# A change to a kernel

A Trainium2 kernel in raw Bass. Each change is traced through the code before it is run; then its result is given, and at the end why.

## The inputs

From the reference program:

~~~python
kernel_name = 'mk_decoder_postln_d1_seqx_r8_ba1f30'
~~~

The reference program's inputs, by name, type and shape:

~~~text
x: float32 [32, 64, 512]
ctx_4096: float32 [32, 64, 512]
L0_attn_q_codes: int32 [512, 4096]
L0_attn_q_scales: float32 [4, 4096]
L0_attn_k_codes: int32 [512, 1024]
L0_attn_k_scales: float32 [4, 1024]
L0_attn_v_codes: int32 [512, 1024]
L0_attn_v_scales: float32 [4, 1024]
L0_attn_o_codes: int32 [4096, 512]
L0_attn_o_scales: float32 [32, 512]
L0_ffn_Wg: float32 [1376, 512]
L0_ffn_Wu: float32 [1376, 512]
L0_ffn_Wd: float32 [512, 1376]
L0_ffn_ag: float32 [1376]
L0_ffn_au: float32 [1376]
L0_ffn_ad: float32 [512]
~~~

## The kernel

This version passes the check below. Parts that the changes do not touch are left out, as marked.

~~~python
import numpy as np
from contextlib import ExitStack
import concourse.bass as bass
from concourse import mybir
F32 = mybir.dt.float32
F16 = mybir.dt.float16
BF16 = mybir.dt.bfloat16
I32 = mybir.dt.int32
ALU = mybir.AluOpType
ACT = mybir.ActivationFunctionType
AX = mybir.AxisListType
P = 128
BATCH, SEQ, HID = 32, 64, 512
NH, NKV, HD = 32, 8, 128
REP = NH // NKV
TOK = BATCH * SEQ
TILES = TOK // P
KC = HID // P
QKV = (REP + 2) * HD
ROT = (REP + 1) * HD
GROUP_W = KC * QKV + REP * HID
CHUNK = 640
# ... lines 23 to 28 stand in the diff
FFN_W = 2 * KC * INTER + IC * HID
FCH = UNITS // STEP - TILES // STEP
WSCALE = 64.0
EPS = 1e-5
def in_range(n, lo, hi):
    return not isinstance(n, int) or lo <= n < hi
def last(end, step):
    return end - step + 1
def above(n, count):
    return not isinstance(n, int) or count > 0
def attention(nc, keep, x_nat, x_t, w_codes, w_scales, cos_d, sin_d, mask_d, ident_d, ffn_d):
    acc, xth, xtl, ffn_w, ident = keep["acc"], keep["xth"], keep["xtl"], keep["ffn_w"], keep["ident"]
    with ExitStack() as ctx:
        def sb(name, shape, dt):
            return ctx.enter_context(nc.sbuf_tensor(name, shape, dt))
        def pb(name, cols):
            return ctx.enter_context(nc.psum_tensor(name, [P, cols], F32))
        def sem(name):
            return ctx.enter_context(nc.semaphore(name))
        wh = sb("wh", [P, 2 * GROUP_W], F16)
        wl = sb("wl", [P, 2 * GROUP_W], F16)
        codes = sb("codes", [P, 2, CHUNK], I32)
# ... lines 51 to 57 stand in the diff
        mask = sb("mask", [P, REP * P], BF16)
        identb = sb("identb", [P, P], BF16)
# ... lines 60 to 77 left out
        ps_s = pb("ps_s", 512)
        ps_p = pb("ps_p", 512)
# ... lines 80 to 86 stand in the diff
        consts = sem("consts")
        xth_ready, xtl_ready = sem("xth_ready"), sem("xtl_ready")
        w32_ready, wh_ready, wl_ready = sem("w32_ready"), sem("wh_ready"), sem("wl_ready")
        ffn_ready = sem("ffn_ready")
# ... lines 91 to 99 left out
        acc_added = sem("acc_added")
# ... lines 101 to 106 left out
        def _(sp):
# ... lines 108 to 116 left out
            for dst, src in ((cos, cos_d), (sin, sin_d), (mask32, mask_d), (ident, ident_d)):
                sp.dma_start(dst[:], src).then_inc(const_in, 16)
            sp.dma_start(acc[:], x_nat.rearrange("t p f -> p t f")).then_inc(x_in, 16)
            with sp.Fori(2, last(NKV * NCHUNK, 2), 2) as c:
                load_chunk(c, 0)
# ... lines 122 to 131 stand in the diff
                        pool.wait_ge(ffn_ready, load_ffn)
                    pool.dma_start(ffn32[:], ffn_d[bass.ds(load_ffn, 1), :, :].rearrange("a p f -> p (a f)")
                                   ).then_inc(ffn_in, 16)
                if in_range(n, 1, UNITS + 1):
                    pool.wait_ge(inv_ready, n)
                    if above(n, n - 1):
                        pool.wait_ge(p_t, n - 1)
                    nc.gpsimd.tensor_tensor(
                        probn[:], prob[:],
                        inv[:, 1 - par, :].unsqueeze(2).to_broadcast([P, REP, P]),
                        ALU.mult).then_inc(prob_ready, 1)
                if in_range(n, 0, UNITS):
                    pool.wait_ge(rot_parts, 2 * n + 2)
                    if above(n, n):
                        pool.wait_ge(qk_t, n)
                    nc.gpsimd.tensor_tensor(rot[:], rot_c[:], rot_s[:], ALU.add).then_inc(rotated, 1)
# ... lines 148 to 154 stand in the diff
                body(n0, False)
            slot(UNITS, 0, None)
        @block.scalar
        def _(act):
            act.wait_ge(const_in, 64)
            nc.scalar.activation(identb[:], ident[:], ACT.Copy)
            nc.scalar.activation(mask[:].rearrange("p (h k) -> p h k", h=REP),
                                 mask32[:].unsqueeze(1).to_broadcast([P, REP, P]), ACT.Copy).then_inc(consts, 1)
            def chunk_high(c, buf):
# ... lines 164 to 175 stand in the diff
                    if above(n, n - 1):
                        act.wait_ge(prob_ready, n - 1)
# ... lines 178 to 195 left out
                if in_range(n, 1, UNITS + 1):
                    act.wait_ge(pv_done, n)
                    nc.scalar.activation(oth[:, 1 - par, :], ps_o[:], ACT.Copy).then_inc(oth_ready, 1)
# ... lines 199 to 212 stand in the diff
                body(n0, False)
            slot(UNITS, 0, None, 0)
        @block.vector
        def _(dve):
            def dequantise(c, buf):
                dve.wait_ge(chunk_in[buf], c // 2 * 32 + 32)
                if above(c, c - 1):
                    dve.wait_ge(wh_ready, c - 1)
                    dve.wait_ge(wl_ready, c - 1)
                nc.vector.scalar_tensor_tensor(w32[:, buf, :], codes[:, buf, :], -8.0, scales[:, buf, :],
                                               ALU.add, ALU.mult).then_inc(w32_ready, 1)
            def chunk_low(c, buf):
                dve.wait_ge(wh_ready, c + 1)
# ... lines 226 to 243 stand in the diff
                                            AX.X, ALU.max, negate=True).then_inc(max_ready, 1)
                if chunk is not None:
                    if above(n, n):
                        dve.wait_ge(qkv_done, n)
                    if above(n, n - 2):
                        dve.wait_ge(out_done, n - 2)
# ... lines 250 to 263 stand in the diff
                        dve.wait_ge(rotated, n)
                    nc.vector.tensor_tensor(rot_c[:], ps_qkv[:, 0:ROT], cos[:], ALU.mult).then_inc(rot_parts, 1)
                    src = ps_qkv[:, 0:ROT].rearrange("p (i two) -> p two i", two=2)
# ... lines 267 to 280 left out
                if in_range(n, 1, UNITS + 1):
                    dve.wait_ge(oth_ready, n)
                    nc.vector.tensor_tensor(otl[:, 1 - par, :], ps_o[:], oth[:, 1 - par, :],
                                            ALU.subtract).then_inc(otl_ready, 1)
                if in_range(n, 0, UNITS):
                    dve.wait_ge(qkh_ready, n + 1)
# ... lines 287 to 311 stand in the diff
                            xh = xth[:, k, bass.ds(xcol(n), P)]
                            xl = xtl[:, k, bass.ds(xcol(n), P)]
                            nc.tensor.matmul(out, xh, wh[:, at], start=(k == 0), stop=False)
# ... lines 315 to 324 left out
                def project(h):
                    if not in_range(n, 2, UNITS + 2):
                        return
                    if h == 0:
                        pe.wait_ge(otl_ready, n - 1)
                        if above(n, n - 2):
                            pe.wait_ge(acc_added, n - 2)
                    w = bass.ds(wcol(n + 2 * TILES - 2, KC * QKV + h * HID), HID)
                    oh = oth[:, par, h * P:(h + 1) * P]
                    nc.tensor.matmul(ps_out[:], oh, wh[:, w], start=(h == 0), stop=False)
                    nc.tensor.matmul(ps_out[:], oh, wl[:, w], start=False, stop=False)
                    m = nc.tensor.matmul(ps_out[:], otl[:, par, h * P:(h + 1) * P], wh[:, w],
                                         start=False, stop=(h == REP - 1))
                    if h == REP - 1:
                        m.then_inc(out_done, 1)
# ... lines 340 to 360 left out
                if in_range(n, 0, UNITS):
# ... lines 362 to 374 left out
                                             stop=(h == REP - 1))
# ... lines 376 to 398 stand in the diff
        dve.wait_ge(sem_dve, n)
    v, root, r, a = (work[:, i, :] for i in range(4))
    step(nc.vector.reciprocal(r, root), count + 1)
    step(nc.vector.tensor_tensor(a, r, r, ALU.mult), count + 2)
    step(nc.vector.tensor_tensor(root, a, v, ALU.mult), count + 3)
    step(nc.vector.tensor_scalar(a, root, -0.5, 1.5, ALU.mult, ALU.add), count + 4)
    step(nc.vector.tensor_tensor(rstd[:], r, a, ALU.mult), count + 5)
    return count + 5
def normalise(nc, out, tile, meanvar, rstd, t):
    mean = meanvar[:, bass.ds(t, 1), 0:1].rearrange("p a f -> p (a f)")
    return nc.vector.tensor_scalar(out, tile, mean, rstd[:, bass.ds(t, 1)], ALU.subtract, ALU.mult)
def cross_attention(nc, keep, ctx_nat, ctx_t):
    acc, ident = keep["acc"], keep["ident"]
    SCALE = float(SEQ) ** -0.5
    VC = SEQ + 1
    FILLS = 7
    with ExitStack() as ctx:
        def sb(name, shape, dt):
            return ctx.enter_context(nc.sbuf_tensor(name, shape, dt))
        def pb(name, cols, dt=F32):
# ... lines 419 to 425 stand in the diff
        identh = sb("identh", [P, P], F16)
        ct32 = sb("ct32", [P, 2, TOK], F32)
        vth = sb("vth", [P, KC, BATCH, VC], F16)
        vtl = sb("vtl", [P, KC, BATCH, SEQ], F16)
        ctx32 = sb("ctx32", [P, 2, HID], F32)
        q_pair = sb("q_pair", [P, 4, HID], F16)
        k_pair = sb("k_pair", [P, 4, HID], F16)
        q_high = sb("q_high", [P, 4, HID], F16)
        k_low = sb("k_low", [P, 4, HID], F16)
# ... lines 435 to 446 left out
        stat = sem("stat1")
        root = sem("root1")
        ct_in = [sem("ct_in0"), sem("ct_in1")]
        vth_ready, vtl_ready = sem("vth_ready"), sem("vtl_ready")
# ... lines 451 to 454 left out
        high_ready, low_ready = sem("high_ready"), sem("low_ready")
# ... lines 456 to 458 left out
        pv_done, inv_ready, un_ready, un_t, x_added = (
            sem("pv_done1"), sem("inv_ready1"), sem("un_ready"), sem("un_t"), sem("x_added"))
        def mine(b):
            return slice(0, SEQ) if b % 2 == 0 else slice(SEQ, P)
        def other(b):
            return slice(SEQ, P) if b % 2 == 0 else slice(0, SEQ)
        block = ctx.enter_context(nc.Block())
        def run(eng, slot, first, end):
            for s in range(first, 4):
                slot(s, s % 4)
            with eng.Fori(4, last(BATCH - 4, 4), 4) as s0:
                for j in range(4):
                    slot(s0 + j, j)
            for s in range(BATCH - 4, end):
                slot(s, s % 4)
        @block.sync
        def _(sp):
            for k in range(KC):
                if k >= 2:
                    sp.wait_ge(vtl_ready, k - 1)
                sp.dma_start(ct32[:, k % 2, :], ctx_t[k, :, :]).then_inc(ct_in[k % 2], 16)
            def load(t, buf):
                if above(t, 2 * t - 2):
                    sp.wait_ge(low_ready, 2 * t - 2)
                sp.dma_start(ctx32[:, buf, :], ctx_nat[bass.ds(t, 1), :, :].rearrange("a p f -> p (a f)")
                             ).then_inc(ctx_in[buf], 16)
            load(0, 0)
            load(1, 1)
            with sp.Fori(2, last(TILES, 2), 2) as t:
                load(t, 0)
                load(t + 1, 1)
        @block.gpsimd
        def _(pool):
# ... lines 492 to 498 left out
            def slot(s, j):
                if in_range(s, 2, BATCH + 2):
                    for mc in range(KC):
                        pool.wait_ge(ph_ready, (s - 2) * KC + mc + 1)
                        nc.gpsimd.tensor_tensor(pl[:, j % 2, mc, :], e32[:, mc % 2, :], ph[:, j % 2, mc, :],
                                                ALU.subtract).then_inc(pl_ready, 1)
            run(pool, slot, 0, BATCH + 2)
# ... lines 506 to 536 stand in the diff
                        if above(c, c - 1):
                            act.wait_ge(pl_ready, c - 1)
                        nc.scalar.activation(e32[:, mc % 2, :], ps_e[mc % 2][:], ACT.Exp,
                                             scale=SCALE).then_inc(exp_ready, 1)
                        if mc == 0 and above(s, s - 3):
# ... lines 542 to 559 stand in the diff
            norm(0)
# ... lines 561 to 577 stand in the diff
                if in_range(s, 1, BATCH + 1):
                    dve.wait_ge(parts_t, s)
                    b1 = (j - 1) % 4
                    at = other(b1).start
                    nc.vector.tensor_copy(k_low[at:at + 2, b1, :], ps_n[0:2, 0:HID]).then_inc(row_ready, 1)
                if j % 2 == 1 and in_range(s, 0, BATCH - 4):
                    norm((s + 3) // 2)
                for mc in range(KC):
                    if in_range(s, 0, BATCH):
# ... lines 587 to 594 stand in the diff
                        dve.wait_ge(parts_t, s - 1)
                    nc.vector.tensor_copy(negmax_parts[:, j % 2, :, 0], negmax[:, j % 2, :]).then_inc(parts_ready, 1)
                    dve.wait_ge(parts_ready, 2 * s + 1)
                    nc.vector.tensor_tensor(negmax_parts[:, j % 2, :, 1], negmax[:, j % 2, :],
                                            negmax_parts[:, j % 2, :, 0], ALU.subtract).then_inc(parts_ready, 1)
                if j % 2 == 1 and in_range(s, 5, BATCH + 5):
                    t = (s - 5) // 2
# ... lines 602 to 607 stand in the diff
                    v = ps_v[b3 % 2][:, 0:KC * VC].rearrange("p (n c) -> p n c", n=KC)
                    nc.vector.reciprocal(inv[:, b3 % 2, :], v[:, :, SEQ]).then_inc(inv_ready, 1)
                    dve.wait_ge(inv_ready, s - 2)
                    at = SEQ * (b3 % 2)
# ... lines 612 to 617 stand in the diff
            pe.wait_ge(fills, FILLS)
            pe.wait_ge(ident_ready, 1)
            def attend(s, j, n):
# ... lines 621 to 631 left out
                for mc in range(KC):
                    full, part = out[:, n * VC:(n + 1) * VC], out[:, n * VC:n * VC + SEQ]
                    high = vth[:, mc, bass.ds(s - 3, 1), :].rearrange("p a c -> p (a c)")
# ... lines 635 to 683 left out
                attend(s, j, 3)
# ... lines 685 to 692 stand in the diff
    with ExitStack() as ctx:
        def sb(name, shape, dt):
# ... lines 695 to 729 stand in the diff
                                 ).then_inc(small_in, 16)
# ... lines 731 to 752 stand in the diff
                    act.wait_ge(gu_done, u + 1)
                    nc.scalar.activation(gate[0:r, par, :], ps_g[par][0:r, :], ACT.Silu,
# ... lines 755 to 856 stand in the diff
        def sb(name, shape, dt):
            return ctx.enter_context(nc.sbuf_tensor(name, shape, dt))
        keep = {
            "acc": sb("acc", [P, TILES, HID], F32),
            "xth": sb("xth", [P, KC, TOK], F16),
# ... lines 862 to 867 stand in the diff
        feed_forward(nc, keep, ag_d, au_d, ad_d, out_d)
# ... lines 869 to 880 left out
def pack_group(q, k, v, o):
    parts = [q.reshape(KC, -1, NKV, REP * HD), k.reshape(KC, -1, NKV, HD), v.reshape(KC, -1, NKV, HD)]
    qkv = np.concatenate(parts, axis=3).transpose(2, 1, 0, 3)
    rows = o.reshape(NKV, REP, -1, HID).transpose(0, 2, 1, 3)
# ... lines 885 to 897 left out
def kernel(x, ctx_4096, L0_attn_q_codes, L0_attn_q_scales, L0_attn_k_codes, L0_attn_k_scales,
# ... lines 899 to 919 left out
    for name, v in host.items():
        v = np.ascontiguousarray(v)
        arrays[f"in_{name}"] = v
        args[name] = nc.dram_tensor(f"in_{name}", v.shape, mybir.dt.from_np(v.dtype), kind="ExternalInput").ap()
    args["out_d"] = nc.dram_tensor("out_0", (TILES, P, HID), F32, kind="ExternalOutput").ap()
# ... lines 925 to 927 left out
~~~

## The check

Each version is built for the chip and then run in the instruction-level simulator with its race detector on. The run must end, and the outputs must be finite and agree with the reference within bounds. A version can fail by a data race, a semaphore race, a deadlock, NaN or inf, wrong values, a read of memory that it has not written, or a refusal by the build. The simulator fills memory that was never written with NaN and refuses most reads of bytes that still belong to an earlier tile.

## Change 1, to the kernel above

~~~diff
--- before.py
+++ after.py
@@ -23,6 +23,7 @@
 NCHUNK = GROUP_W // CHUNK
 UNITS = NKV * TILES
 STEP = 4
+XB = STEP * P
 INTER = 1376
 IC = -(-INTER // P)
 ILAST = INTER - (IC - 1) * P
@@ -51,7 +52,7 @@
         scales = sb("scales", [P, 2, CHUNK], F32)
         w32 = sb("w32", [P, 2, CHUNK], F32)
         ffn32 = sb("ffn32", [P, CHUNK], F32)
-        xt32 = sb("xt32", [P, TOK], F32)
+        xt32 = sb("xt32", [P, 2, KC, XB], F32)
         cos = sb("cos", [P, ROT], F32)
         sin = sb("sin", [P, ROT], F32)
         mask32 = sb("mask32", [P, P], F32)
@@ -80,7 +81,7 @@
         ps_o = pb("ps_o", 512)
         ps_out = pb("ps_out", 512)
         const_in = sem("const_in")
-        xt_in = sem("xt_in")
+        xt_in = [sem("xt_in0"), sem("xt_in1")]
         x_in = sem("x_in")
         chunk_in = [sem("chunk_in0"), sem("chunk_in1")]
         ffn_in = sem("ffn_in")
@@ -122,10 +123,13 @@
                 load_chunk(c + 1, 1)
         @block.gpsimd
         def _(pool):
-            pool.dma_start(xt32[:], x_t[0, :, :]).then_inc(xt_in, 16)
-            for k in range(1, KC):
-                pool.wait_ge(xtl_ready, k)
-                pool.dma_start(xt32[:], x_t[k, :, :]).then_inc(xt_in, 16)
+            def load_x(i):
+                if i >= 2:
+                    pool.wait_ge(xtl_ready, i - 1)
+                pool.dma_start(xt32[:, i % 2], x_t[:, :, i * XB:(i + 1) * XB].rearrange("k p c -> p k c")
+                               ).then_inc(xt_in[i % 2], 16)
+            load_x(0)
+            load_x(1)
             def slot(n, par, load_ffn):
                 if load_ffn is not None:
                     if above(n, load_ffn):
@@ -148,7 +152,10 @@
             def body(n0, ffn):
                 for j in range(STEP):
                     slot(n0 + j, j % 2, n0 // STEP if ffn and j == 0 else None)
-            body(0, True)
+            for j in range(STEP):
+                slot(j, j % 2, 0 if j == 0 else None)
+                if j + 2 < TOK // XB:
+                    load_x(j + 2)
             with pool.Fori(STEP, last(UNITS - TILES, STEP), STEP) as n0:
                 body(n0, True)
             with pool.Fori(UNITS - TILES, last(UNITS, STEP), STEP) as n0:
@@ -164,12 +171,13 @@
                 act.wait_ge(w32_ready, c + 1)
                 nc.scalar.activation(wh[:, bass.ds(c % (2 * NCHUNK) * CHUNK, CHUNK)], w32[:, buf, :],
                                      ACT.Copy, scale=WSCALE).then_inc(wh_ready, 1)
+            def x_high(i):
+                act.wait_ge(xt_in[i % 2], 16 * (i // 2 + 1))
+                nc.scalar.activation(xth[:, :, i * XB:(i + 1) * XB], xt32[:, i % 2], ACT.Copy).then_inc(xth_ready, 1)
             for c in range(NCHUNK):
                 chunk_high(c, c % 2)
-                if c % 2 == 1:
-                    k = c // 2
-                    act.wait_ge(xt_in, 16 * (k + 1))
-                    nc.scalar.activation(xth[:, k, :], xt32[:], ACT.Copy).then_inc(xth_ready, 1)
+                if c == 0:
+                    x_high(0)
             def slot(n, par, chunk, buf):
                 if in_range(n, 1, UNITS + 1):
                     act.wait_ge(max_ready, n)
@@ -199,14 +207,16 @@
                 if in_range(n, 0, UNITS):
                     act.wait_ge(qk_t, n + 1)
                     nc.scalar.activation(qkh[:], ps_qk[:, 0:ROT], ACT.Copy).then_inc(qkh_ready, 1)
-            def body(n0, chunks):
+            def body(n0, chunks, x_blocks=0):
                 for j in range(STEP):
                     slot(n0 + j, j % 2, n0 // 2 + NCHUNK + j // 2 if chunks and j % 2 == 0 else None, j // 2)
+                    if j + 1 < x_blocks:
+                        x_high(j + 1)
                     if chunks and j == 3:
                         act.wait_ge(ffn_in, n0 // STEP * 16 + 16)
                         nc.scalar.activation(ffn_w[:, bass.ds(n0 // STEP * CHUNK, CHUNK)], ffn32[:],
                                              ACT.Copy).then_inc(ffn_ready, 1)
-            body(0, True)
+            body(0, True, TOK // XB)
             with act.Fori(STEP, last(UNITS - TILES, STEP), STEP) as n0:
                 body(n0, True)
             with act.Fori(UNITS - TILES, last(UNITS, STEP), STEP) as n0:
@@ -226,18 +236,19 @@
                 at = bass.ds(c % (2 * NCHUNK) * CHUNK, CHUNK)
                 nc.vector.scalar_tensor_tensor(wl[:, at], w32[:, buf, :], WSCALE, wh[:, at],
                                                ALU.mult, ALU.subtract).then_inc(wl_ready, 1)
+            def x_low(i):
+                dve.wait_ge(xth_ready, i + 1)
+                at = slice(i * XB, (i + 1) * XB)
+                nc.vector.tensor_tensor(xtl[:, :, at], xt32[:, i % 2], xth[:, :, at],
+                                        ALU.subtract).then_inc(xtl_ready, 1)
             dequantise(0, 0)
             for c in range(NCHUNK):
                 if c + 1 < NCHUNK:
                     dequantise(c + 1, (c + 1) % 2)
                 chunk_low(c, c % 2)
-                if c % 2 == 1:
-                    k = c // 2
-                    dve.wait_ge(xth_ready, k + 1)
-                    nc.vector.tensor_tensor(xtl[:, k, :], xt32[:], xth[:, k, :],
-                                            ALU.subtract).then_inc(xtl_ready, 1)
-            dve.wait_ge(x_in, 16)
-            def slot(n, par, chunk, buf):
+                if c == 0:
+                    x_low(0)
+            def slot(n, par, chunk, buf, final=False):
                 if in_range(n, 1, UNITS + 1):
                     dve.wait_ge(scores, n)
                     nc.vector.tensor_reduce(negmax[:, 1 - par, :], ps_s[:].rearrange("p (h k) -> p h k", h=REP),
@@ -250,14 +261,20 @@
                     dequantise(chunk, buf)
                 if in_range(n, 3, UNITS + 3):
                     dve.wait_ge(out_done, n - 2)
+                    if isinstance(n, int) and n == 3:
+                        dve.wait_ge(x_in, 16)
                     if above(n, n - 3):
                         dve.wait_ge(acc_added, n - 3)
                     tile = acc[:, bass.ds((n + 2 * TILES - 3) % TILES, 1), :].rearrange("p a f -> p (a f)")
                     nc.vector.scalar_tensor_tensor(tile, ps_out[:], 1.0 / WSCALE, tile,
                                                    ALU.mult, ALU.add).then_inc(acc_added, 1)
+                if final:
+                    dve.wait_ge(acc_added, n - 2)
                 if in_range(n, 1, UNITS + 1):
                     dve.wait_ge(exp_ready, n)
                     nc.vector.reciprocal(inv[:, 1 - par, :], sums[:, 1 - par, :]).then_inc(inv_ready, 1)
+                if final:
+                    tile_statistics(nc, acc, keep["stats"], (n + 2 * TILES - 3) % TILES)
                 if in_range(n, 0, UNITS):
                     dve.wait_ge(qkv_done, n + 1)
                     if above(n, n):
@@ -287,25 +304,33 @@
                     nc.vector.tensor_tensor(qkl[:], ps_qk[:, 0:ROT], qkh[:], ALU.subtract).then_inc(qkl_ready, 1)
             def body(n0, chunks):
                 for j in range(STEP):
-                    slot(n0 + j, j % 2, n0 // 2 + NCHUNK + j // 2 if chunks and j % 2 == 0 else None, j // 2)
-            body(0, True)
+                    slot(n0 + j, j % 2, n0 // 2 + NCHUNK + j // 2 if chunks and j % 2 == 0 else None, j // 2,
+                         not chunks)
+            for j in range(STEP):
+                slot(j, j % 2, NCHUNK + j // 2 if j % 2 == 0 else None, j // 2)
+                if j + 1 < TOK // XB:
+                    x_low(j + 1)
             with dve.Fori(STEP, last(UNITS - TILES, STEP), STEP) as n0:
                 body(n0, True)
             with dve.Fori(UNITS - TILES, last(UNITS, STEP), STEP) as n0:
                 body(n0, False)
             for n in range(UNITS, UNITS + 3):
-                slot(n, n % 2, None, 0)
+                slot(n, n % 2, None, 0, True)
         @block.tensor
         def _(pe):
             pe.wait_ge(consts, 1)
             def slot(n, par):
                 if in_range(n, 0, UNITS):
-                    pe.wait_ge(wl_ready, n // TILES * NCHUNK + NCHUNK)
-                    if isinstance(n, int) and n == 0:
-                        pe.wait_ge(xtl_ready, KC)
+                    first = isinstance(n, int) and n == 0
+                    if first:
+                        pe.wait_ge(xtl_ready, 1)
+                    if not first:
+                        pe.wait_ge(wl_ready, n // TILES * NCHUNK + NCHUNK)
                     if above(n, n):
                         pe.wait_ge(vl_ready, n)
                     for k in range(KC):
+                        if first:
+                            pe.wait_ge(wl_ready, -(-(k + 1) * QKV // CHUNK))
                         for w_at, width, ps_at in ((0, 512, 0), (512, QKV - 512, 512)):
                             at = bass.ds(wcol(n, k * QKV + w_at), width)
                             out = ps_qkv[:, ps_at:ps_at + width]
@@ -376,23 +401,22 @@
                     m.then_inc(scores, 1)
             for n in range(STEP):
                 slot(n, n % 2)
+            pe.wait_ge(xtl_ready, TOK // XB)
             with pe.Fori(STEP, last(UNITS, STEP), STEP) as n0:
                 for j in range(STEP):
                     slot(n0 + j, j % 2)
             for n in range(UNITS, UNITS + 2):
                 slot(n, n % 2)
-def norm_statistics(nc, dve, act_wait, acc, stats, meanvar, rstd, work, sem_dve, count):
-    with dve.Fori(0, TILES, 1) as t:
-        nc.vector.bn_stats(stats[:, bass.ds(t, 1), :].rearrange("p a f -> p (a f)"),
-                           acc[:, bass.ds(t, 1), :].rearrange("p a f -> p (a f)")).then_inc(sem_dve, 1)
-    count += TILES
-    dve.wait_ge(sem_dve, count)
-    for t in range(TILES):
+def tile_statistics(nc, acc, stats, t):
+    return nc.vector.bn_stats(stats[:, bass.ds(t, 1), :].rearrange("p a f -> p (a f)"),
+                              acc[:, bass.ds(t, 1), :].rearrange("p a f -> p (a f)"))
+def norm_variance(nc, dve, stats, meanvar, work, sem_dve, count):
+    n = work.shape[2]
+    for t in range(n):
         nc.vector.bn_aggr(meanvar[:, t, :], stats[:, t, :]).then_inc(sem_dve, 1)
-    count += TILES
-    dve.wait_ge(sem_dve, count)
+    dve.wait_ge(sem_dve, count + n)
     nc.vector.tensor_scalar(work[:, 0, :], meanvar[:, :, 1], EPS, None, ALU.add).then_inc(sem_dve, 1)
-    return count + 1
+    return count + n + 1
 def norm_rstd(nc, dve, rstd, work, sem_dve, count):
     def step(ins, n):
         ins.then_inc(sem_dve, 1)
@@ -419,7 +443,7 @@
             return ctx.enter_context(nc.psum_tensor(name, [P, cols], dt))
         def sem(name):
             return ctx.enter_context(nc.semaphore(name))
-        stats = sb("stats1", [P, TILES, 6], F32)
+        stats = keep["stats"]
         meanvar = sb("meanvar1", [P, TILES, 2], F32)
         work = sb("work1", [P, 4, TILES], F32)
         rstd = sb("rstd1", [P, TILES], F32)
@@ -506,31 +530,29 @@
         @block.scalar
         def _(act):
             nc.scalar.activation(identh[:], ident[:], ACT.Copy).then_inc(ident_ready, 1)
-            for k in range(KC):
-                act.wait_ge(ct_in[k % 2], 16 * (k // 2 + 1))
-                nc.scalar.activation(vth[:, k, :, 0:SEQ], ct32[:, k % 2, :].rearrange("p (b c) -> p b c", b=BATCH),
-                                     ACT.Copy).then_inc(vth_ready, 1)
-            act.wait_ge(stat, 2 * TILES + 1)
+            act.wait_ge(stat, TILES + 1)
             nc.scalar.activation(work[:, 1, :], work[:, 0, :], ACT.Sqrt).then_inc(root, 1)
             def prepare(b, j, part):
-                i = j % 4
                 if part == 0:
                     act.wait_ge(x1_ready, b // 2 + 1)
                     if above(b, KC * (b - 3)):
                         act.wait_ge(s_done, KC * (b - 3))
-                    nc.scalar.activation(q_pair[mine(j), i, :], acc[mine(j), bass.ds(b // 2, 1), :]
-                                         .rearrange("p a f -> p (a f)"), ACT.Copy)
-                    return
-                if part == 1:
+                    nc.scalar.activation(q_pair[mine(j), j, :], acc[mine(j), bass.ds(b // 2, 1), :]
+                                         .rearrange("p a f -> p (a f)"), ACT.Copy).then_inc(high_ready, 1)
+                else:
                     act.wait_ge(ctx_in[j // 2], b // 4 * 16 + 16)
-                half = mine(j) if part == 1 else other(j)
-                e = nc.scalar.activation(k_pair[half, i, :], ctx32[mine(j), j // 2, :], ACT.Copy)
-                if part == 2:
-                    e.then_inc(high_ready, 1)
-            for part in range(3):
-                prepare(0, 0, part)
+                    nc.scalar.activation(k_pair[mine(j), j, :], ctx32[mine(j), j // 2, :],
+                                         ACT.Copy).then_inc(high_ready, 1)
+            def ctx_high(k):
+                act.wait_ge(ct_in[k % 2], 16 * (k // 2 + 1))
+                nc.scalar.activation(vth[:, k, :, 0:SEQ], ct32[:, k % 2, :].rearrange("p (b c) -> p b c", b=BATCH),
+                                     ACT.Copy).then_inc(vth_ready, 1)
+            prepare(0, 0, 0)
+            prepare(0, 0, 1)
             def slot(s, j):
                 for mc in range(KC):
+                    if mc < 2 and in_range(s, 0, BATCH - 1):
+                        prepare(s + 1, (j + 1) % 4, mc)
                     if in_range(s, 2, BATCH + 2):
                         c = (s - 2) * KC + mc
                         act.wait_ge(s_done, c + 1)
@@ -542,18 +564,15 @@
                             act.wait_ge(pv_done, s - 3)
                         act.wait_ge(exp_ready, c + 1)
                         nc.scalar.activation(ph[:, j % 2, mc, :], e32[:, mc % 2, :], ACT.Copy).then_inc(ph_ready, 1)
-                    if mc < 3 and in_range(s, 0, BATCH - 1):
-                        prepare(s + 1, (j + 1) % 4, mc)
+                if isinstance(s, int) and s < 2:
+                    ctx_high(2 * s)
+                    ctx_high(2 * s + 1)
             run(act, slot, 0, BATCH + 2)
         @block.vector
         def _(dve):
-            norm_statistics(nc, dve, None, acc, stats, meanvar, rstd, work, stat, 0)
-            for k in range(KC):
-                dve.wait_ge(vth_ready, k + 1)
-                nc.vector.tensor_tensor(vtl[:, k, :, :], ct32[:, k % 2, :].rearrange("p (b c) -> p b c", b=BATCH),
-                                        vth[:, k, :, 0:SEQ], ALU.subtract).then_inc(vtl_ready, 1)
+            done = norm_variance(nc, dve, stats, meanvar, work, stat, 0)
             dve.wait_ge(root, 1)
-            norm_rstd(nc, dve, rstd, work, stat, 2 * TILES + 1)
+            norm_rstd(nc, dve, rstd, work, stat, done)
             def norm(t):
                 tile = acc[:, bass.ds(t, 1), :].rearrange("p a f -> p (a f)")
                 normalise(nc, tile, tile, meanvar, rstd, t).then_inc(x1_ready, 1)
@@ -561,17 +580,22 @@
             norm(1)
             dve.wait_ge(fills, FILLS)
             def prepare(b, j, part):
-                i = j % 4
                 if part == 0:
-                    dve.wait_ge(high_ready, b + 1)
+                    dve.wait_ge(high_ready, 2 * b + 1)
                     dve.wait_ge(x1_ready, b // 2 + 1)
-                    nc.vector.tensor_tensor(q_pair[other(j), i, :], acc[mine(j), bass.ds(b // 2, 1), :]
-                                            .rearrange("p a f -> p (a f)"), q_pair[mine(j), i, :], ALU.subtract)
+                    nc.vector.tensor_tensor(q_pair[other(j), j, :], acc[mine(j), bass.ds(b // 2, 1), :]
+                                            .rearrange("p a f -> p (a f)"), q_pair[mine(j), j, :], ALU.subtract)
                 elif part == 1:
-                    nc.vector.tensor_tensor(k_low[mine(j), i, :], ctx32[mine(j), j // 2, :],
-                                            k_pair[mine(j), i, :], ALU.subtract)
+                    nc.vector.tensor_copy(q_high[mine(j), j, :], q_pair[mine(j), j, :])
+                    dve.wait_ge(high_ready, 2 * b + 2)
+                    nc.vector.tensor_copy(k_pair[other(j), j, :], k_pair[mine(j), j, :])
                 else:
-                    nc.vector.tensor_copy(q_high[mine(j), i, :], q_pair[mine(j), i, :]).then_inc(low_ready, 1)
+                    nc.vector.tensor_tensor(k_low[mine(j), j, :], ctx32[mine(j), j // 2, :],
+                                            k_pair[mine(j), j, :], ALU.subtract).then_inc(low_ready, 1)
+            def ctx_low(k):
+                dve.wait_ge(vth_ready, k + 1)
+                nc.vector.tensor_tensor(vtl[:, k, :, :], ct32[:, k % 2, :].rearrange("p (b c) -> p b c", b=BATCH),
+                                        vth[:, k, :, 0:SEQ], ALU.subtract).then_inc(vtl_ready, 1)
             for part in range(3):
                 prepare(0, 0, part)
             def slot(s, j):
@@ -587,8 +611,11 @@
                         dve.wait_ge(smax_done, s * KC + mc + 1)
                         nc.vector.tensor_reduce(negmax[:, j % 2, mc:mc + 1], ps_s[mc % 2][:], AX.X, ALU.max,
                                                 negate=True).then_inc(max_ready, 1)
-                    if mc < 3 and in_range(s, 0, BATCH - 1):
-                        prepare(s + 1, (j + 1) % 4, mc)
+                    if mc > 0 and in_range(s, 0, BATCH - 1):
+                        prepare(s + 1, (j + 1) % 4, mc - 1)
+                if isinstance(s, int) and s < 2:
+                    ctx_low(2 * s)
+                    ctx_low(2 * s + 1)
                 if in_range(s, 0, BATCH):
                     dve.wait_ge(max_ready, KC * (s + 1))
                     if above(s, s - 1):
@@ -602,6 +629,7 @@
                     dve.wait_ge(un_t, t + 1)
                     tile = acc[:, bass.ds(t, 1), :].rearrange("p a f -> p (a f)")
                     nc.vector.tensor_tensor(tile, ps_x[:], tile, ALU.add).then_inc(x_added, 1)
+                    dve.wait_ge(x_added, t + 1)
                 if in_range(s, 3, BATCH + 3):
                     b3 = (j - 3) % 4
                     dve.wait_ge(pv_done, s - 2)
@@ -612,6 +640,8 @@
                     nc.vector.tensor_tensor(un[:, b3 // 2, :, at:at + SEQ], v[:, :, 0:SEQ],
                                             inv[:, b3 % 2, :].unsqueeze(2).to_broadcast([P, KC, SEQ]),
                                             ALU.mult).then_inc(un_ready, 1)
+                if j % 2 == 1 and in_range(s, 5, BATCH + 5):
+                    tile_statistics(nc, acc, stats, (s - 5) // 2)
             run(dve, slot, 0, BATCH + 4)
         @block.tensor
         def _(pe):
@@ -685,8 +715,10 @@
             run(pe, slot, 0, BATCH + 4)
 def feed_forward(nc, keep, ag_d, au_d, ad_d, out_d):
     acc, xth, xtl, ffn_w, ident = keep["acc"], keep["xth"], keep["xtl"], keep["ffn_w"], keep["ident"]
-    GROUPS = TOK // 512
-    GT = TILES // GROUPS
+    GT = 4
+    GROUPS = TILES // GT
+    GTOK = GT * P
+    T_AT = {3 + 2 * i: i for i in range(GT)}
     w_gate = ffn_w[:, 0:KC * INTER].rearrange("p (k i) -> p k i", k=KC)
     w_up = ffn_w[:, KC * INTER:2 * KC * INTER].rearrange("p (k i) -> p k i", k=KC)
     w_down = ffn_w[:, 2 * KC * INTER:FFN_W].rearrange("p (c h) -> p c h", c=IC)
@@ -695,35 +727,41 @@
             return ctx.enter_context(nc.sbuf_tensor(name, shape, dt))
         def sem(name):
             return ctx.enter_context(nc.semaphore(name))
-        stats = sb("stats2", [P, TILES, 6], F32)
+        stats = keep["stats"]
         meanvar = sb("meanvar2", [P, TILES, 2], F32)
         work = sb("work2", [P, 4, TILES], F32)
         rstd = sb("rstd2", [P, TILES], F32)
+        stats3 = sb("stats3", [P, GT, 6], F32)
+        meanvar3 = sb("meanvar3", [P, GT, 2], F32)
+        work3 = sb("work3", [P, 4, GT], F32)
+        rstd3 = sb("rstd3", [P, GT], F32)
         ag = sb("ag", [P, IC], F32)
         au = sb("au", [P, IC], F32)
         ad = sb("ad", [P, HID], F32)
-        gate = sb("gate", [P, 2, 512], F32)
-        h32 = sb("h32", [P, 2, 512], F32)
-        hh = sb("hh", [P, 2, 512], F16)
-        hl = sb("hl", [P, 2, 512], F16)
-        y = sb("y", [P, 2, HID], F32)
+        gate = sb("gate", [P, 2, GTOK], F32)
+        h32 = sb("h32", [P, 2, GTOK], F32)
+        hh = sb("hh", [P, 2, GTOK], F16)
+        hl = sb("hl", [P, 2, GTOK], F16)
+        y = sb("y", [P, GT, HID], F32)
         staged = sb("staged", [P, 2, HID], F32)
         banks = [ctx.enter_context(nc.psum_tensor(f"ps_c{i}", [P, 512], F32)) for i in range(8)]
-        ps_g, ps_u, ps_d = banks[0:2], banks[2:4], banks[4:8]
-        stat, root = sem("stat2"), sem("root2")
+        ps_g, ps_u, ps_t, ps_d = banks[0:2], banks[2], banks[3], banks[4:8]
+        stat, root, stat3, root3 = sem("stat2"), sem("root2"), sem("stat3"), sem("root3")
         small_in = sem("small_in")
         x2_ready, x2_t, x2h_ready, x2l_ready = sem("x2_ready"), sem("x2_t"), sem("x2h_ready"), sem("x2l_ready")
         gu_done, gate_ready, h32_ready, hh_ready, hl_ready = (
             sem("gu_done"), sem("gate_ready"), sem("h32_ready"), sem("hh_ready"), sem("hl_ready"))
-        down_done, y_ready, y_added = sem("down_done"), sem("y_ready"), sem("y_added")
+        down_done, y_ready, y_added, y_stats = sem("down_done"), sem("y_ready"), sem("y_added"), sem("y_stats")
         x3_ready, out_sent = sem("x3_ready"), sem("out_sent")
         block = ctx.enter_context(nc.Block())
         def rows(ic):
             return P if ic < IC - 1 else ILAST
+        def tile_of(t):
+            return acc[:, bass.ds(t, 1), :].rearrange("p a f -> p (a f)")
         @block.sync
         def _(sp):
-            for v, src in ((ag, ag_d), (au, au_d)):
-                with nc.allow_non_contiguous_dma("one column per chunk"):
+            with nc.allow_non_contiguous_dma("one column per chunk"):
+                for v, src in ((ag, ag_d), (au, au_d)):
                     sp.dma_start(v[:, 0:IC - 1], src[0:(IC - 1) * P].rearrange("(c p) -> p c", p=P)
                                  ).then_inc(small_in, 16)
                     sp.dma_start(v[0:ILAST, IC - 1:IC], src[(IC - 1) * P:INTER].rearrange("(p c) -> p c", c=1)
@@ -731,22 +769,21 @@
             sp.dma_start(ad[:], ad_d.rearrange("(a f) -> a f", a=1).to_broadcast([P, HID])).then_inc(small_in, 16)
             with sp.Fori(0, TILES, 1) as t:
                 sp.wait_ge(x3_ready, t + 1)
-                sp.dma_start(out_d[bass.ds(t, 1), :, :].rearrange("a p f -> p (a f)"),
-                             acc[:, bass.ds(t, 1), :].rearrange("p a f -> p (a f)")).then_inc(out_sent, 16)
+                sp.dma_start(out_d[bass.ds(t, 1), :, :].rearrange("a p f -> p (a f)"), tile_of(t)
+                             ).then_inc(out_sent, 16)
             sp.wait_ge(out_sent, 16 * TILES)
         @block.scalar
         def _(act):
-            act.wait_ge(stat, 2 * TILES + 1)
+            act.wait_ge(stat, TILES + 1)
             nc.scalar.activation(work[:, 1, :], work[:, 0, :], ACT.Sqrt).then_inc(root, 1)
-            def high(t, j):
+            def high(t):
                 act.wait_ge(x2_t, t + 1)
-                nc.scalar.activation(xth[:, :, bass.ds(t * P, P)], ps_g[j][:].rearrange("p (k c) -> p k c", k=KC),
+                nc.scalar.activation(xth[:, :, bass.ds(t * P, P)], ps_t[:].rearrange("p (k c) -> p k c", k=KC),
                                      ACT.Copy).then_inc(x2h_ready, 1)
-            with act.Fori(0, last(TILES, 2), 2) as t:
-                high(t, 0)
-                high(t + 1, 1)
-            act.wait_ge(small_in, 80)
-            with act.Fori(0, GROUPS, 1) as g:
+            def root_of(g):
+                act.wait_ge(stat3, 10 * g + GT + 1)
+                nc.scalar.activation(work3[:, 1, :], work3[:, 0, :], ACT.Sqrt).then_inc(root3, 1)
+            def group(g, finish, prepare):
                 for ic in range(IC):
                     r, par = rows(ic), ic % 2
                     u = g * IC + ic
@@ -755,102 +792,154 @@
                                          scale=ag[0:r, ic:ic + 1]).then_inc(gate_ready, 1)
                     act.wait_ge(h32_ready, u + 1)
                     nc.scalar.activation(hh[0:r, par, :], h32[0:r, par, :], ACT.Copy).then_inc(hh_ready, 1)
-            act.wait_ge(stat, 4 * TILES + 7)
-            nc.scalar.activation(work[:, 1, :], work[:, 0, :], ACT.Sqrt).then_inc(root, 1)
+                    if prepare and ic in T_AT:
+                        high((g + 1) * GT + T_AT[ic])
+                    if finish and ic == GT + 1:
+                        root_of(g - 1)
+            for t in range(GT):
+                high(t)
+            act.wait_ge(small_in, 80)
+            group(0, False, True)
+            with act.Fori(1, GROUPS - 1, 1) as g:
+                group(g, True, True)
+            group(GROUPS - 1, True, False)
+            root_of(GROUPS - 1)
         @block.vector
         def _(dve):
-            n = norm_statistics(nc, dve, None, acc, stats, meanvar, rstd, work, stat, 0)
+            n = norm_variance(nc, dve, stats, meanvar, work, stat, 0)
             dve.wait_ge(root, 1)
-            n = norm_rstd(nc, dve, rstd, work, stat, n)
-            def norm(t):
-                tile = acc[:, bass.ds(t, 1), :].rearrange("p a f -> p (a f)")
-                return normalise(nc, tile, tile, meanvar, rstd, t)
-            def low(t, j):
+            norm_rstd(nc, dve, rstd, work, stat, n)
+            def norm(t, j):
                 if above(t, t - 1):
                     dve.wait_ge(x2_t, t - 1)
-                tile = acc[:, bass.ds(t, 1), :].rearrange("p a f -> p (a f)")
-                normalise(nc, staged[:, j, :], tile, meanvar, rstd, t)
-                norm(t).then_inc(x2_ready, 1)
+                normalise(nc, staged[:, j, :], tile_of(t), meanvar, rstd, t).then_inc(x2_ready, 1)
+                normalise(nc, tile_of(t), tile_of(t), meanvar, rstd, t)
+            def low(t):
                 dve.wait_ge(x2h_ready, t + 1)
-                nc.vector.tensor_tensor(xtl[:, :, bass.ds(t * P, P)], ps_g[j][:].rearrange("p (k c) -> p k c", k=KC),
+                nc.vector.tensor_tensor(xtl[:, :, bass.ds(t * P, P)], ps_t[:].rearrange("p (k c) -> p k c", k=KC),
                                         xth[:, :, bass.ds(t * P, P)], ALU.subtract).then_inc(x2l_ready, 1)
-            low(0, 0)
-            low(1, 1)
-            with dve.Fori(2, last(TILES, 2), 2) as t:
-                low(t, 0)
-                low(t + 1, 1)
-            dve.wait_ge(small_in, 80)
-            with dve.Fori(0, GROUPS, 1) as g:
+            def scaled(g):
+                dve.wait_ge(down_done, g + 1)
+                for tt in range(GT):
+                    nc.vector.tensor_tensor(y[:, tt, :], ps_d[tt][:], ad[:], ALU.mult).then_inc(y_ready, 1)
+            def added(g, tt):
+                t = g * GT + tt
+                dve.wait_ge(y_ready, t + 1)
+                nc.vector.tensor_tensor(tile_of(t), y[:, tt, :], tile_of(t), ALU.add).then_inc(y_added, 1)
+            def measured(g, tt):
+                nc.vector.bn_stats(stats3[:, tt, :], tile_of(g * GT + tt)).then_inc(y_stats, 1)
+            def variance(g):
+                norm_variance(nc, dve, stats3, meanvar3, work3, stat3, 10 * g)
+            def deviation(g):
+                dve.wait_ge(root3, g + 1)
+                norm_rstd(nc, dve, rstd3, work3, stat3, 10 * g + GT + 1)
+            def send(g, tt):
+                t = g * GT + tt
+                normalise(nc, tile_of(t), tile_of(t), meanvar3, rstd3, tt).then_inc(x3_ready, 1)
+            def group(g, finish, prepare):
+                if finish:
+                    scaled(g - 1)
                 for ic in range(IC):
                     r, par = rows(ic), ic % 2
                     u = g * IC + ic
+                    if finish and 1 <= ic <= GT:
+                        dve.wait_ge(y_added, (g - 1) * GT + ic)
+                    if finish and ic == GT + 1:
+                        dve.wait_ge(y_stats, g * GT)
                     dve.wait_ge(gate_ready, u + 1)
-                    nc.vector.scalar_tensor_tensor(h32[0:r, par, :], ps_u[par][0:r, :], au[0:r, ic:ic + 1],
+                    nc.vector.scalar_tensor_tensor(h32[0:r, par, :], ps_u[0:r, :], au[0:r, ic:ic + 1],
                                                    gate[0:r, par, :], ALU.mult, ALU.mult).then_inc(h32_ready, 1)
                     dve.wait_ge(hh_ready, u + 1)
                     nc.vector.tensor_tensor(hl[0:r, par, :], h32[0:r, par, :], hh[0:r, par, :],
                                             ALU.subtract).then_inc(hl_ready, 1)
-                dve.wait_ge(down_done, g + 1)
-                for tt in range(GT):
-                    t = g * GT + tt
-                    nc.vector.tensor_tensor(y[:, tt % 2, :], ps_d[tt][:], ad[:], ALU.mult).then_inc(y_ready, 1)
-                    dve.wait_ge(y_ready, t + 1)
-                    tile = acc[:, bass.ds(t, 1), :].rearrange("p a f -> p (a f)")
-                    nc.vector.tensor_tensor(tile, y[:, tt % 2, :], tile, ALU.add).then_inc(y_added, 1)
-            dve.wait_ge(y_added, TILES)
-            n = norm_statistics(nc, dve, None, acc, stats, meanvar, rstd, work, stat, n)
-            dve.wait_ge(root, 2)
-            n = norm_rstd(nc, dve, rstd, work, stat, n)
-            with dve.Fori(0, TILES, 1) as t:
-                norm(t).then_inc(x3_ready, 1)
+                    if prepare:
+                        if ic in T_AT:
+                            low((g + 1) * GT + T_AT[ic])
+                        if ic + 2 in T_AT:
+                            norm((g + 1) * GT + T_AT[ic + 2], T_AT[ic + 2] % 2)
+                    if finish:
+                        if ic < GT:
+                            added(g - 1, ic)
+                        if 1 <= ic <= GT:
+                            measured(g - 1, ic - 1)
+                        if ic == GT + 1:
+                            variance(g - 1)
+                        if ic == GT + 2:
+                            deviation(g - 1)
+                        if GT + 3 <= ic < 2 * GT + 3:
+                            send(g - 1, ic - GT - 3)
+            norm(0, 0)
+            for t in range(1, GT):
+                norm(t, t % 2)
+                low(t - 1)
+            low(GT - 1)
+            dve.wait_ge(small_in, 80)
+            group(0, False, True)
+            with dve.Fori(1, GROUPS - 1, 1) as g:
+                group(g, True, True)
+            group(GROUPS - 1, True, False)
+            scaled(GROUPS - 1)
+            for tt in range(GT):
+                added(GROUPS - 1, tt)
+                dve.wait_ge(y_added, (GROUPS - 1) * GT + tt + 1)
+                measured(GROUPS - 1, tt)
+            dve.wait_ge(y_stats, TILES)
+            variance(GROUPS - 1)
+            deviation(GROUPS - 1)
+            for tt in range(GT):
+                send(GROUPS - 1, tt)
         @block.tensor
         def _(pe):
             def transpose(t, j):
                 pe.wait_ge(x2_ready, t + 1)
-                if above(t, t - 1):
-                    pe.wait_ge(x2l_ready, t - 1)
+                if above(t, t):
+                    pe.wait_ge(x2l_ready, t)
                 for k in range(KC):
-                    m = nc.tensor.transpose(ps_g[j][:, k * P:(k + 1) * P],
-                                            staged[:, j, k * P:(k + 1) * P], ident[:])
+                    m = nc.tensor.transpose(ps_t[:, k * P:(k + 1) * P], staged[:, j, k * P:(k + 1) * P], ident[:])
                 m.then_inc(x2_t, 1)
-            transpose(0, 0)
-            transpose(1, 1)
-            with pe.Fori(2, last(TILES, 2), 2) as t:
-                transpose(t, 0)
-                transpose(t + 1, 1)
-            pe.wait_ge(x2l_ready, TILES)
             def down(g, ic):
                 r, par = rows(ic), ic % 2
                 pe.wait_ge(hl_ready, g * IC + ic + 1)
                 for tt in range(GT):
+                    if ic == 0 and above(g, GT * (g - 1) + tt + 1):
+                        pe.wait_ge(y_ready, GT * (g - 1) + tt + 1)
                     c = slice(tt * P, (tt + 1) * P)
                     nc.tensor.matmul(ps_d[tt][:], hh[0:r, par, c], w_down[0:r, ic, :], start=(ic == 0), stop=False)
                     m = nc.tensor.matmul(ps_d[tt][:], hl[0:r, par, c], w_down[0:r, ic, :], start=False,
                                          stop=(ic == IC - 1))
                 if ic == IC - 1:
                     m.then_inc(down_done, 1)
-            def group(g):
+            def project(g, ic, out, w):
+                r = rows(ic)
+                c = slice(ic * P, ic * P + r)
+                for k in range(KC):
+                    nc.tensor.matmul(out[0:r, :], w[:, k, c], xth[:, k, bass.ds(g * GTOK, GTOK)],
+                                     start=(k == 0), stop=False)
+                    m = nc.tensor.matmul(out[0:r, :], w[:, k, c], xtl[:, k, bass.ds(g * GTOK, GTOK)],
+                                         start=False, stop=(k == KC - 1))
+                return m
+            def group(g, prepare):
+                pe.wait_ge(x2l_ready, GT * (g + 1))
                 for ic in range(IC):
-                    r, par = rows(ic), ic % 2
-                    c = slice(ic * P, ic * P + r)
-                    free = g * IC + ic - 1 if ic >= 2 else g * IC
+                    u = g * IC + ic
+                    if prepare and ic in T_AT:
+                        transpose((g + 1) * GT + T_AT[ic], T_AT[ic] % 2)
+                    free = u - 1 if ic >= 2 else u - ic
                     if above(g, free):
-                        pe.wait_ge(h32_ready, free)
-                    for out, w in ((ps_g, w_gate), (ps_u, w_up)):
-                        for k in range(KC):
-                            nc.tensor.matmul(out[par][0:r, :], w[:, k, c], xth[:, k, bass.ds(g * 512, 512)],
-                                             start=(k == 0), stop=False)
-                            m = nc.tensor.matmul(out[par][0:r, :], w[:, k, c], xtl[:, k, bass.ds(g * 512, 512)],
-                                                 start=False, stop=(k == KC - 1))
-                    m.then_inc(gu_done, 1)
-                    if ic == 1 and above(g, GT * g):
-                        pe.wait_ge(y_added, GT * g)
+                        pe.wait_ge(gate_ready, free)
+                    project(g, ic, ps_g[ic % 2], w_gate)
+                    if above(g, u):
+                        pe.wait_ge(h32_ready, u)
+                    project(g, ic, ps_u, w_up).then_inc(gu_done, 1)
                     if ic >= 1:
                         down(g, ic - 1)
                 down(g, IC - 1)
-            group(0)
-            with pe.Fori(1, GROUPS, 1) as g:
-                group(g)
+            for t in range(GT):
+                transpose(t, t % 2)
+            group(0, True)
+            with pe.Fori(1, GROUPS - 1, 1) as g:
+                group(g, True)
+            group(GROUPS - 1, False)
 def decoder_layer(nc, x_nat, x_t, ctx_nat, ctx_t, w_codes, w_scales, ffn_d, ag_d, au_d, ad_d,
                   cos_d, sin_d, mask_d, ident_d, out_d):
     with ExitStack() as ctx:
@@ -862,6 +951,7 @@
             "xtl": sb("xtl", [P, KC, TOK], F16),
             "ffn_w": sb("ffn_w", [P, FCH * CHUNK], F16),
             "ident": sb("ident", [P, P], F32),
+            "stats": sb("stats", [P, TILES, 6], F32),
         }
         attention(nc, keep, x_nat, x_t, w_codes, w_scales, cos_d, sin_d, mask_d, ident_d, ffn_d)
         cross_attention(nc, keep, ctx_nat, ctx_t)
~~~

### Trace

1. Inventory, in diff order.
 - Constants: `XB = STEP * P` = 512. `xt32` becomes [P, 2, KC, XB] F32. `xt_in` becomes two semaphores.
 - Attention, gpsimd: `load_x(i)` replaces the per-k loads. Blocks 2 and 3 are loaded after slots 0 and 1.
 - Attention, scalar: `x_high(0)` after chunk 0, then `x_high(1..3)` after slots 0..2.
 - Attention, vector: `x_low` mirrors this. The `x_in` wait moves to n == 3. `final` adds a wait on `acc_added` and `tile_statistics` into `keep["stats"]`.
 - Attention, tensor: slot 0 waits `xtl_ready` 1 and `wl_ready` per k. `xtl_ready` 4 is awaited before the loop.
 - Norm helpers: `norm_statistics` is split, and the stat count becomes TILES + 1.
 - Cross attention, scalar and vector: the `vth`/`vtl` loops become `ctx_high`/`ctx_low`, called at the end of slots 0 and 1. `prepare` is rearranged, and `high_ready` now counts two per b. Statistics are taken per tile.
 - Feed-forward: banks are `ps_g` 0-1, `ps_u` 2, `ps_t` 3, `ps_d` 4-7. Normalisation, transposes and output are spread through the groups, with new `stat3`, `root3`, `y_stats`.
 - `keep` gains `stats`.

2. Attention x blocks. Does slot n read columns before they are split? Block 0 holds tokens 0..511, which are tiles 0..3, and PE runs slots 0..3 after `pe.wait_ge(xtl_ready, 1)`. From slot 4 on, `pe.wait_ge(xtl_ready, TOK // XB)` demands 4. `load_x(2)` waits `xtl_ready` 1 before overwriting buffer 0, and `load_x(3)` waits 2. `x_high(2)` waits `xt_in[0]` at 32. Pool issues `load_x(2)` after its slot 0 and `load_x(3)` after slot 1, while DVE's `x_low(1)` follows DVE slot 0, so no printed wait points backwards here. The helper `xcol` is in lines left out; a tile-order column is assumed by both versions.

3. First-slot weights. `-(-(k + 1) * QKV // CHUNK)` with QKV = 768 and CHUNK = 640 gives 2, 3, 4, 5. Columns needed end at 768, 1536, 2304, 3072, and those chunks end at 1280, 1920, 2560, 3200. The output-projection columns start at 3072 and are first read at slot 2, where slot 1 has already waited `wl_ready` 8. The counts cover the reads.

4. `final` statistics. UNITS = 128, TILES = 16. At n = 112 the tile index is (112 + 32 - 3) % 16 = 13, a tile not yet finished; it is measured again at n = 128, where 157 % 16 = 13. Slots 115..127 measure tiles 0..12 after the last head group, and 128..130 measure 13..15. The wait `acc_added >= n - 2` equals the count after that slot's add. The `x_in` wait at n == 3 precedes the first add to `acc`. Values come out right.

5. Space. `xt32` grows from 8192 to 16384 bytes per partition, and `stats` adds 384. Lines 60 to 77 are left out, so the total cannot be formed; the printed buffers with the keep buffers come to about 184448 bytes, against the roughly 208 KiB the Trainium skill's SBUF page calls usable. Nothing printed shows an overflow.

6. Cross attention: who loads `ctx32`, and when? The scalar engine now runs `prepare(0, 0, 0)` and `prepare(0, 0, 1)` before any slot. The second executes `act.wait_ge(ctx_in[j // 2], b // 4 * 16 + 16)`, that is `ctx_in[0] >= 16`. The only printed increment of `ctx_in[0]` is in the sync engine's `load(t, buf)`, first called as `load(0, 0)`. That call stands after the sync engine's loop `for k in range(KC)`, and no hunk touches it.

7. Run that sync loop. k = 0 and k = 1 issue at once into both `ct32` buffers. At k = 2 it executes `sp.wait_ge(vtl_ready, k - 1)`, needing `vtl_ready >= 1`; k = 3 needs 2. Only then does `load(0, 0)` issue. Who raises `vtl_ready`? After the change only `ctx_low(k)` does, and its first calls are at the end of DVE slot 0 (`if isinstance(s, int) and s < 2:`).

8. Can DVE reach the end of slot 0? Before `run`, it executes `prepare(0, 0, part)` for parts 0..2. Part 1 has `dve.wait_ge(high_ready, 2 * b + 2)`, so it needs `high_ready >= 2`. The first increment is the `q_pair` activation of ACT's part 0; the second is the `k_pair` activation of ACT's part 1, which sits behind the `ctx_in[0]` wait. `ctx_low(0)` additionally waits `vth_ready` 1 from `ctx_high(0)`, which is after that same ACT wait.

9. Could another path break the circle? The removed scalar loop over k raised `vth_ready`, and the removed vector loop raised `vtl_ready`, all before any `prepare`; that let the sync queue get past k = 2 and 3. Both loops are gone. Lines 492 to 498 of gpsimd are left out, but the printed `ctx_in` producer is `load` on sync. The waits therefore form: SP at `vtl_ready >= 1`, needing DVE `ctx_low(0)`; DVE at `high_ready >= 2`, needing ACT; ACT at `ctx_in[0] >= 16`, needing SP's later `load(0, 0)`. An engine's stream is sequential, so SP cannot issue past its wait. The circle closes on every schedule.

10. Norm start of the same phase, to see that this point is reached. `norm_variance` raises `stat` to 17, ACT waits TILES + 1 = 17, the root is taken, `norm_rstd` continues from 17, and `norm(0)` gives `x1_ready` 1. ACT's part 0 then runs. Execution does arrive at the circle.

11. Feed-forward, briefly. `stat3` advances 4 + 1 + 5 = 10 per group, matching `10 * g`. With IC = 11, sends fall on ic 7..10. For `ps_g`, ic = 0 waits `gate_ready >= u`, which covers the previous group's ic = 10 in the same bank. For `ps_u`, `h32_ready >= u` covers unit u - 1. `ps_t` waits `x2l_ready >= t`. `ps_d[tt]` waits for `y_ready`. Norm t at ic - 2, transpose at ic and low at ic point forwards. No fault appears, though this phase would not be reached.

12. Weighing: the attention and feed-forward rearrangements hold up in the printed lines. The cross-attention start has a three-engine circle among sync, scalar and vector that does not depend on timing. The forecast is a hang in the second phase, before any wrong value could be compared.

Verdict before the run: it deadlocks (chance of passing: 3 in 100).

### Result

The version deadlocked.

~~~text
DeadlockException: Deadlock detected!
simulate(): machine quiescent with 45 timeline(s) still parked — deadlock:
  core 0 I-2331: parked on SemWait { wait: SyncWait { sync_type: semaphore, id: 140, ant_name: Some("vtl_ready"), wait_mode: sem_ge_imm, wait_value: Some(1), wait_reg: None }, receive_overhead_ns: 0 }
  core 0 I-2381: parked on SemWait { wait: SyncWait { sync_type: semaphore, id: 155, ant_name: Some("ph_ready"), wait_mode: sem_ge_imm, wait_value: Some(1), wait_reg: None }, receive_overhead_ns: 35 }
  core 0 I-2537: parked on SemWait { wait: SyncWait { sync_type: semaphore, id: 141, ant_name: Some("ctx_in0"), wait_mode: sem_ge_imm, wait_value: Some(16), wait_reg: None }, receive_overhead_ns: 8 }
[cut]
~~~

## Trying a fix

Steps 6 to 9 found it: I-2331 is the sync engine at `vtl_ready` 1, I-2537 waits for `ctx_in0` 16. The repair is to issue `load(0, 0)` ahead of the k = 2 wait. I-2381 is parked at `ph_ready` 1, likely downstream; the message is cut.

~~~diff
--- before.py
+++ after.py
@@ -498,8 +498,4 @@
         @block.sync
         def _(sp):
-            for k in range(KC):
-                if k >= 2:
-                    sp.wait_ge(vtl_ready, k - 1)
-                sp.dma_start(ct32[:, k % 2, :], ctx_t[k, :, :]).then_inc(ct_in[k % 2], 16)
             def load(t, buf):
                 if above(t, 2 * t - 2):
@@ -509,4 +505,8 @@
             load(0, 0)
             load(1, 1)
+            for k in range(KC):
+                if k >= 2:
+                    sp.wait_ge(vtl_ready, k - 1)
+                sp.dma_start(ct32[:, k % 2, :], ctx_t[k, :, :]).then_inc(ct_in[k % 2], 16)
             with sp.Fori(2, last(TILES, 2), 2) as t:
                 load(t, 0)
~~~

The first two `ctx32` loads have no wait, so scalar and vector can reach `ctx_low(0)` and `ctx_low(1)`, which free both `ct32` buffers. `load(2, 0)` is first needed by `prepare(4, 0, 1)` in slot 3, after those splits. Counts and space stay the same. The risk is a left-out tensor wait for `vtl_ready` before slot 2, or a race in a phase not yet run. Chance of passing: 85 in 100.

The patched version passed the check.

The pass confirms that the rest of the second phase and the third phase also run to the end in the simulator; the patched version was not run on a chip. The patch cures the fault and adds no wait. It gives up only the place of the `ct32` loads, all four of which are now issued behind the first two `ctx32` loads. The forecast's risks, a left-out tensor wait and a race further on, did not appear. No second printed place needs mending.

## Why change 1 failed

The rule that decides the case comes from the code: a wait blocks everything that follows it on the same engine, even a load that itself waits on nothing. The Trainium skill's DMA page adds that a DMA's semaphore wait happens on the issuing sequencer, so a chip would hang too (not run). Before the change, the scalar and vector `vth`/`vtl` loops ran ahead of any `prepare`, so sync got through.

The trace in hindsight. Steps 6 to 9 decided it. Steps 1 and 7 place the vector `ctx_low` calls at the end of the slot, as step 8's question does; they stand after the `mc` loop, ahead of the `negmax_parts` work, which leaves the circle unchanged. Recounted, these hold: chunk counts 2, 3, 4, 5; tile 141 % 16 = 13; `stat` 17; 10 per group on `stat3`.

Step 2 rested on the unseen `xcol`, step 5 on a total that could not be formed and step 9 on the unseen gpsimd lines. The patched version keeps the attention and feed-forward rearrangements, so its pass supports steps 2 to 5 and 11 in the simulator.

To carry over. When a change moves consumer work later or splits it into slots, recheck the issue order of the DMA queue feeding it: a load that the early work now needs may sit behind a load that waits on the postponed work.
